# A change to a kernel

A Trainium2 kernel in raw Bass. Each change is traced through the code before it is run; then its result is given, and at the end why.

## The inputs

The reference program's inputs, by name, type and shape:

~~~text
x: float32 [16, 224, 512]
ctx_1024: float32 [16, 750, 512]
L0_attn_wq: float32 [512, 512]
L0_attn_aq: float32 [16, 512]
L0_attn_bq: float32 [512, 16]
L0_attn_wk: float32 [512, 512]
L0_attn_ak: float32 [16, 512]
L0_attn_bk: float32 [512, 16]
L0_attn_wv: float32 [512, 512]
L0_attn_av: float32 [16, 512]
L0_attn_bv: float32 [512, 16]
L0_attn_wo: float32 [512, 512]
L0_attn_ao: float32 [16, 512]
L0_attn_bo: float32 [512, 16]
L0_xattn_sa_wq: float32 [512, 512]
L0_xattn_sa_bq: float32 [512]
L0_xattn_sa_wk: float32 [512, 512]
L0_xattn_sa_bk: float32 [512]
L0_xattn_sa_wv: float32 [512, 512]
L0_xattn_sa_bv: float32 [512]
L0_xattn_ln1_g: float32 [512]
L0_xattn_ln1_b: float32 [512]
L0_xattn_ca_wq: float32 [512, 512]
L0_xattn_ca_bq: float32 [512]
L0_xattn_ca_wk: float32 [512, 512]
L0_xattn_ca_bk: float32 [512]
L0_xattn_ca_wv: float32 [512, 512]
L0_xattn_ca_bv: float32 [512]
L0_xattn_ln2_g: float32 [512]
L0_xattn_ln2_b: float32 [512]
L0_xattn_fc1_w: float32 [512, 2048]
L0_xattn_fc1_b: float32 [2048]
L0_xattn_fc2_w: float32 [2048, 512]
L0_xattn_fc2_b: float32 [512]
L0_xattn_ln3_g: float32 [512]
L0_xattn_ln3_b: float32 [512]
L0_ffn_w1: float32 [2048, 512]
L0_ffn_b1: float32 [2048]
L0_ffn_w2: float32 [512, 2048]
L0_ffn_b2: float32 [512]
~~~

## The kernel

This version passes the check below. Parts that the changes do not touch are left out, as marked.

~~~python
from contextlib import ExitStack
import math
import concourse.bass as bass
from concourse import mybir
ALU = mybir.AluOpType
ACT = mybir.ActivationFunctionType
AX = mybir.AxisListType
F32 = mybir.dt.float32
F16 = mybir.dt.float16
BF16 = mybir.dt.bfloat16
P = 128
D = 512
DC = D // P
T = 224
HD = 32
GH = P // HD
G = D // P
TILES = (0, T - P)
S_X, S_WEIGHT = 4.0, 16.0
S_STACK = S_X * S_WEIGHT
S_ACT = 16.0
# ... lines 22 to 24 left out
S_QK = S_STACK * S_STACK
ROOT = math.sqrt(HD)
EXP_SCALE = 1.0 / (S_QK * ROOT)
# ... lines 28 to 31 left out
VW = 2 * HD + 1
ST_RING = 3
FF = 2048
KC_CROSS = 125
KT_PAD = 752
# ... lines 37 to 81 left out
def wait(eng, sem, value):
    if not isinstance(value, int) or value > 0:
        eng.wait_ge(sem, value)
def wait_apart(eng, sem, value, passed):
    wait(eng, sem, value)
# ... lines 87 to 91 left out
class WeightSplit:
    RING, PS_RING = 4, 3
    def __init__(self, sem, pieces, loras, stage, ab, ps):
        self.pieces, self.loras, self.stage, self.ab, self.ps = pieces, loras, stage, ab, ps
# ... lines 96 to 98 left out
    def bank(self, n):
        return self.ps[:, 2 * (n % self.PS_RING):2 * (n % self.PS_RING) + 2, :]
    def sync(self, sp):
        for n, (src, _, _) in enumerate(self.pieces):
# ... lines 103 to 105 left out
    def tensor(self, pe):
        pe.wait_ge(self.ab_loaded, 32 * len(self.loras))
        for n in range(len(self.pieces)):
            if n >= self.PS_RING:
                pe.wait_ge(self.merged, n - self.PS_RING + 1)
            for c in range(2):
                at = (n % 2 * 2 + c) * P
                last = pe.matmul(self.bank(n)[:, c, :], self.ab[:, n // 2, 0, at:at + P], self.ab[:, n // 2, 1, :],
                                 start=True, stop=True)
            last.then_inc(self.lora_full, 1)
    def scalar_start(self, act):
        for n, lora in enumerate(self.loras):
            for k in range(2):
                act.dma_start(self.ab[:, n, k, :], lora[k]).then_inc(self.ab_loaded, 16)
    def scalar(self, act):
        for n, (_, hi, _) in enumerate(self.pieces):
            act.wait_ge(self.merged, n + 1)
            act.mul(hi, self.stage[:, n % self.RING], S_WEIGHT).then_inc(self.w_hi_done, 1)
    def vector(self, dve):
        def low(n):
# ... lines 126 to 129 left out
        for n in range(len(self.pieces)):
# ... lines 131 to 133 left out
            dve.scalar_tensor_tensor(stage, self.bank(n), 1.0 / 16, stage, ALU.mult, ALU.add).then_inc(self.merged, 1)
            if n:
                low(n - 1)
        low(len(self.pieces) - 1)
class Preparation:
    def __init__(self, sem, small, pieces, memory, sums):
# ... lines 140 to 149 left out
        for k, (kind, *_) in enumerate(pieces):
# ... lines 151 to 199 left out
    def vector(self, dve, m):
# ... lines 201 to 203 left out
        if self.pieces[k][0] == "sum":
            column = self.pieces[k][2]
            dve.wait_ge(self.loaded[k % 2], self.loads[k % 2][k // 2] + 16)
            dve.tensor_reduce(self.sums[:, column:column + 1], self.rows[:, k % 2, :], AX.X, ALU.add,
                              apply_absolute_value=True).then_inc(self.summed, 1)
        elif self.pieces[k][0] == "mean" and self.pieces[k][1] == 3:
            dve.wait_ge(self.sums_in, 16)
            sums = self.rows.rearrange("p s n -> p (s n)").rearrange("p (k w i) -> p w k i", w=2, i=8)
            dve.tensor_reduce(self.inverse, sums, AX.XY, ALU.add).then_inc(self.mean_step, 1)
# ... lines 213 to 217 left out
    def gpsimd(self, pool, m):
# ... lines 219 to 224 left out
        wait(pool, self.stored[place], self.stores[place][k // 2])
# ... lines 226 to 241 left out
class Memory:
    def __init__(self, nc, st):
        def sb(name, shape, dt=F32):
            return st.enter_context(nc.sbuf_tensor(f"at_{name}", shape, dt))
        self.sb = sb
        first, second = self.first, self.second = sb("w_first", [P, 8192]), sb("w_second", [P, 6144])
        early, prep, masks = sb("early", [P, 4096]), sb("prep", [P, 4096]), sb("masks", [P, 4 * KT_PAD])
        stacks, values = self.stacks_flat, self.values_flat = sb("stacks", [P, 6 * 1792], F16), sb("values", [P, 6 * 520], F16)
        self.early, self.prep, self.masks = early, prep, masks
        def halves(space, cols):
            return [space[:, n * cols * 2:(n + 1) * cols * 2].bitcast(F16).rearrange("p (c n) -> p c n", c=DC)
                    for n in range(2)]
        self.weights = [halves(first, 2048), halves(second, 1536), halves(first, 1536)]
        self.stage = early[:, :].rearrange("p (r c n) -> p r c n", r=4, c=2)
        self.ab = prep[0:16, :].rearrange("p (n k m) -> p n k m", n=4, k=2)
        self.c_rows = early[:, 0:3072].rearrange("p (c d) -> p c d", d=D)
        self.x_parts = early[0:T // 2, 3072:4096].bitcast(F16).rearrange("p (t i d) -> p t i d", i=2, t=2)
        self.c_parts = prep[:, 0:3072].bitcast(F16).rearrange("p (c i d) -> p c i d", i=2, d=D)
        small = masks[:, :].bitcast(F16)
        self.ot = small[:, 0:1792].rearrange("p (i c t) -> p i c t", i=2, c=DC)
        self.mask_eye = small[:, 1792:1920]
        self.mask_q = small[:, 1920:2144]
        self.mask_k = small[0:T // 2, 2368:2816].rearrange("p (c k) -> p c k", c=2)
        self.ct = [space.bitcast(F16).rearrange("p (i c k) -> p i c k", i=2, c=DC)
                   for space in (masks[:, 0:4 * KT_PAD], second[:, 0:4 * KT_PAD])]
        self.x_rows, self.x_res = sb("x_rows", [P, 2, 2, D]), sb("x_res", [P, 2, 2, D])
        self.xt_flat, self.proj_flat = sb("xt", [P, 1792]), sb("proj", [P, 2048])
        self.xt = self.xt_flat[:, :].bitcast(F16).rearrange("p (b i c t) -> p b i c t", b=2, i=2, c=DC)
        self.proj = self.proj_flat[:, 0:1948].bitcast(F16).rearrange("p (g n) -> p g n", g=2)
        def stack(flat, keys):
            return flat[0:97].rearrange("p (h n) -> p h n", h=GH, n=T + keys)
        def value(flat, chunk, chunks):
            return flat[0:chunk].rearrange("p (c h v) -> p c h v", c=chunks, h=GH)
        self.stacks = [stack(stacks[:, s * 1792:(s + 1) * 1792], T) for s in range(6)]
        self.values = [value(values[:, s * 520:(s + 1) * 520], T // 2, 2) for s in range(6)]
        self.cross_stacks = [stack(flat, 6 * KC_CROSS) for flat in (
            first[:, 6144:8092].bitcast(F16), second[:, 3008:4956].bitcast(F16),
            stacks[:, 3896:7792], stacks[:, 0:3896])]
        self.cross_values = [value(flat, KC_CROSS, 6) for flat in (
# ... lines 281 to 286 stand in the diff
        self.o_sum = sb("o_sum", [P, 2, GH, HD])
        self.rden = sb("rden", [P, 2, 2, GH])
        self.o = self.o_flat[:, :].rearrange("p (b t d) -> p b t d", b=2, t=2)
        self.yn_flat = sb("yn", [P, 2 * D])
        self.z, self.yn, self.y = sb("z", [P, 2, D]), self.yn_flat[:, :].rearrange("p (t d) -> p t d", t=2), sb("y", [P, 2, D])
        self.mx = [sb("mx", [P, 6, 2, GH]), sb("mx_cross", [P, 4, 2, GH])]
        self.mrow = sb("mrow", [GH, 2, T], F16)
        self.stats, self.mv = sb("stats", [P, 2, 6]), sb("mv", [P, 2, 2])
        self.ve, self.rstd = sb("ve", [P, 2]), sb("rstd", [P, 2])
        self.neghalf = sb("neghalf", [P, 2])
        self.ident = sb("ident", [P, P])
        self.v_bias, self.gain, self.shift = sb("v_bias", [P, D]), sb("gain", [P, D]), sb("shift", [P, D])
        self.b2_row = sb("b2_row", [P, D])
# ... lines 300 to 305 stand in the diff
        self.number, self.jobs = {}, []
        self.full_index, self.hi_index, self.free_index = {}, {}, {}
    def take_bank(self, layer, job):
        self.number[job] = len(self.jobs)
        self.jobs.append((layer, job))
    def add(self, layer, job, moved_out, split):
        self.take_bank(layer, job)
        self.full_index[job] = len(self.full_index)
        if moved_out:
            self.free_index[job] = len(self.free_index)
        if split:
            self.hi_index[job] = len(self.hi_index)
    def bank(self, *job):
        return self.number[job] % 2
    def bank_released(self, *job):
        if self.number[job] < 2:
            return None
        layer, last = self.jobs[self.number[job] - 2]
        return layer.released(*last)
class Signals:
    def __init__(self, sem):
        self.x_rows_in = [sem("x_rows_in0"), sem("x_rows_in1")]
        self.x_res_in = [sem("x_res_in0"), sem("x_res_in1")]
        self.proj_full, self.proj_hi, self.proj_free = sem("proj_full"), sem("proj_hi"), sem("proj_free")
        self.spilled = [sem("spilled0"), sem("spilled1")]
        self.stacked = [sem("stacked0"), sem("stacked1")]
        self.mrow_in = [sem("mrow_in0"), sem("mrow_in1")]
        self.qk_full, self.max_done = sem("qk_full"), sem("max_done")
        self.st_full, self.exp_done, self.lo_done, self.pv_done = (
            sem("st_full"), sem("exp_done"), sem("lo_done"), sem("pv_done"))
        self.pv_evac, self.rden_done, self.osum_done, self.o_done = (
            sem("pv_evac"), sem("rden_done"), sem("osum_done"), sem("o_done"))
        self.stats_done, self.mv_done = sem("stats_done"), sem("mv_done")
        self.ve_done, self.rstd_done = sem("ve_done"), sem("rstd_done")
        self.yn_done, self.stored = sem("yn_done"), sem("stored")
        self.w_in, self.z_done, self.res_done = sem("w_in"), sem("z_done"), sem("res_done")
        self.yg_done, self.y_done = sem("yg_done"), sem("y_done")
        self.v_bias_in, self.gain_in = sem("v_bias_in"), sem("gain_in")
# ... lines 344 to 349 left out
class Attention:
    STACK_DMAS = 4
    def __init__(self, nc, signals, index, tag, mem, jobs, x_in, kv_in, x_out, w, biases, norm, before):
        self.index, self.tag, self.mem, self.jobs, self.before = index, tag, mem, jobs, before
        self.x_in, self.kv_in, self.x_out, self.w, self.biases, self.norm = x_in, kv_in, x_out, w, biases, norm
        self.NB = x_in.shape[0]
        self.b0, self.b_end = index * self.NB, (index + 1) * self.NB
        self.cross, self.causal = kv_in is not None, before is None
        self.has_wo = self.causal
        self.KT = kv_in.shape[1] if self.cross else T
        self.NCH = 6 if self.cross else 2
        self.KC = self.KT // self.NCH
# ... lines 362 to 364 left out
        self.P_COLS = T + P if self.causal else 2 * T
# ... lines 366 to 368 left out
        self.stacks, self.values = (mem.cross_stacks, mem.cross_values) if self.cross else (mem.stacks, mem.values)
        self.RING = len(self.stacks)
        self.tile0, self.pair0 = (0, 0) if before is None else (before.tile_end, before.pair_end)
        self.tile_end = self.tile0 + G * self.NB * self.QTILES
        self.pair_end = self.pair0 + G * self.NB * self.PAIRS
        sb = mem.sb
        self.mx, self.mrow = mem.mx[1 if self.cross else 0], mem.mrow
        self.stats, self.mv, self.ve, self.rstd = mem.stats, mem.mv, mem.ve, mem.rstd
        self.spill = nc.dram_tensor(f"{tag}_spill", [2, P, 2 * T + 2 * self.KT], F16).ap()
        s = signals
        if biases is not None:
            self.b_cols, self.b_cols_done = sb(f"{tag}_b_cols", [P, 2, G]), s.b_cols_done
# ... lines 381 to 383 left out
        self.qk_full, self.max_done = s.qk_full, s.max_done
        self.st_full, self.exp_done, self.lo_done, self.pv_done = s.st_full, s.exp_done, s.lo_done, s.pv_done
# ... lines 386 to 399 left out
        else:
            self.UNIT_JOBS, self.LAST_K, self.LAST_V = ["qk", "v0"], "qk", "v0"
            self.HALVED = ["qk", "v0", "y0", "y1"]
            self.IN_JOBS = ["x0", "x1"]
        self.OUT_JOBS = ["ot0", "ot1", "y0", "y1"] if self.has_wo else []
        self.UNSPLIT_JOBS = ["y0", "y1"] if self.cross else ["y0", "y1", "row"]
        self.ALL_JOBS = ([] if self.cross else self.IN_JOBS) + self.OUT_JOBS + self.UNIT_JOBS + ["row"]
        self.full_index, self.hi_index, self.free_index = jobs.full_index, jobs.hi_index, jobs.free_index
    def index_job(self, kind, b, g, n):
        if kind in self.ALL_JOBS and n != "first half":
            self.jobs.add(self, (kind, b, g), not self.by_scalar(kind), kind not in self.UNSPLIT_JOBS)
    def halves_of(self, kind, b, g):
        if kind in self.HALVED:
            yield self, kind, b, g, "first half"
        yield self, kind, b, g, 0
    def inputs(self, b):
        return [(self, kind, self.b0 + b, 0, 0) for kind in self.IN_JOBS]
    def unit(self, u):
        b, g = self.b0 + u // G, u % G
        for kind in self.UNIT_JOBS:
            yield from self.halves_of(kind, b, g)
            if kind == self.LAST_K:
                yield self, "spill", b, g, 0
        yield self, "stack", b, g, 0
    def maxima(self, u):
        return [(self, "max", self.b0 + u // G, u % G, n) for n in range(self.QTILES)]
    def no(self, b, g, per_unit, n):
        return (G * b + g) * per_unit + n
    def tile(self, b, g, n):
        return self.tile0 + (G * (b - self.b0) + g) * self.QTILES + n
    def pair(self, b, g, n):
        return self.pair0 + (G * (b - self.b0) + g) * self.PAIRS + n
    def place(self, b, g):
        return (G * b + g) % self.RING
    def back(self, b, batches):
        return self if b - batches >= self.b0 else self.before
    def qs(self, b, g):
        return self.stacks[self.place(b, g)][:, :, 0:T]
    def ks(self, b, g):
# ... lines 439 to 446 stand in the diff
        if self.by_scalar(kind):
            return self.proj_hi, self.hi_index[kind, b, g] + 1
        return self.proj_free, self.free_index[kind, b, g] + 1
    def inputs_in(self, b, kind):
        if not self.cross:
            return [self.released("x1", b, 0)]
        turn = (b - self.b0) // 2 + 1
        return [(self.xt_in[b % 2], 32 * turn) if kind == "q" else (self.ct_in[b % 2], 96 * turn)]
    def projected(self, b):
        return max(self.full_index[kind, b, G - 1] + 1 for kind in self.UNIT_JOBS)
    def first_stacked(self, b, g):
        return min((self.full_index[kind, b, g], kind) for kind in self.UNIT_JOBS if kind[0] in "qk")[1]
    def first_projected(self, b, g):
        return min((self.full_index[kind, b, g], kind) for kind in self.UNIT_JOBS)[1]
    def last_projected(self):
        return max(self.full_index[kind, self.b_end - 1, G - 1] + 1 for kind in self.UNIT_JOBS)
    def all_projected(self, b, g):
        return max(self.free_index[kind, b, g] + 1 for kind in self.UNIT_JOBS if kind[0] in "qk")
    def stack_count(self, b, g, own):
        return 16 * self.STACK_DMAS * ((G * b + g) // 2 + own)
    def destination(self, kind, b, g, part):
        mem, KC, NCH, KT = self.mem, self.KC, self.NCH, self.KT
        if kind in ("x0", "x1"):
            k = int(kind[1])
            return mem.xt[:, b % 2, part, 2 * k:2 * k + 2, :], P, 2 * T, dict(c=2)
        if kind in ("ot0", "ot1"):
            k = int(kind[2])
            return mem.ot[:, part, 2 * k:2 * k + 2, :], P, 2 * T, dict(c=2)
        proj = mem.proj[:, g % 2, 0:2 * T + 2 * KT]
        q_at, k_at = ((T + KT, T), (0, 2 * T + KT))[part]
        if kind == "qk":
            quarters = proj.rearrange("p (w n) -> p w n", n=T)
            return quarters[:, 2:0:-1, :] if part == 0 else quarters[:, 0:4:3, :], P, 2 * T, dict(c=2)
        if kind == "q":
            return proj[:, q_at:q_at + T], P, T, None
        if kind[0] == "k":
            n = KT // 2
# ... lines 484 to 486 left out
        cols = slice(0, HD) if part == 0 else slice(HD + 1, VW)
        return self.vs(b, g)[:, c0:c1, :, cols], KC, (c1 - c0) * P, dict(c=c1 - c0, h=GH)
    def source(self, kind, b, g, bank):
        _, parts, n, dims = self.destination(kind, b, g, 0)
        ps = self.mem.ps_proj[0:parts, bank, 0:n]
        if dims is None:
            return ps
        if "h" in dims:
            return ps.rearrange("p (c h t) -> p c h t", **dims)
        return ps.rearrange("p (c t) -> p c t", **dims)
    def job_scale(self, kind):
        return S_X if kind[0] in "xo" else 1.0
    def parts_of(self, kind, b, g, bank):
        hi, lo, ps = self.destination(kind, b, g, 0)[0], self.destination(kind, b, g, 1)[0], self.source(kind, b, g, bank)
        if self.biases is None or kind[0] not in "qk":
            return [(hi, lo, ps, None)]
        if kind == "qk":
            return [(hi[:, i, :], lo[:, i, :], ps[:, i, :], self.b_cols[:, i, g:g + 1]) for i in range(2)]
        which = 0 if kind == "q" else 1
        return [(hi, lo, ps, self.b_cols[:, which, g:g + 1])]
    def o_view(self, g, c0, c1):
        return self.mem.o_raw[:, g % 2, :, :].rearrange("p t (h v) -> p t h v", h=GH)[:, :, :, c0:c1]
    def sync(self, sp, kind, b, g, n):
        mem, before = self.mem, self.before
        if kind == "load":
# ... lines 512 to 517 left out
            for t, q0 in enumerate(TILES):
# ... lines 519 to 521 left out
        elif kind == "load c":
            if b == self.b0:
                sp.wait_ge(self.rows_clear, 1)
            wait(sp, self.c_split, 3 * (b - self.b0 - 1) + n + 1 if b > self.b0 else 0)
# ... lines 526 to 529 left out
            else:
                for c in (4, 5):
                    n_rows = min(P, self.KT - c * P)
                    sp.dma_start(mem.c_rows[0:n_rows, c, :], rows[c * P:c * P + n_rows, :]).then_inc(self.c_rows_in[n], 16)
        elif self.cross and kind in ("x0", "x1"):
# ... lines 535 to 541 left out
        elif self.cross and kind in self.IN_JOBS:
# ... lines 543 to 552 left out
        elif kind == "residual":
# ... lines 554 to 559 left out
            for t, q0 in enumerate(TILES):
                sp.dma_start(mem.x_res[:, b % 2, t, :], self.x_in[b - self.b0, q0:q0 + P, :]).then_inc(self.x_res_in[b % 2], 16)
        elif kind == "spill":
            sp.wait_ge(self.proj_free, self.all_projected(b, g))
            wait(sp, self.stacked[g % 2], self.stack_count(b, g, 0))
            sp.dma_start(self.spill[g % 2], mem.proj[:, g % 2, 0:2 * T + 2 * self.KT]).then_inc(self.spilled[g % 2], 16)
        elif kind == "stack":
            sp.wait_ge(self.spilled[g % 2], 16 * ((G * b + g) // 2 + 1))
            width = T + self.KT
            heads, to = self.spill[g % 2].rearrange("(h d) n -> d h n", d=HD), self.stacks[self.place(b, g)]
# ... lines 570 to 574 left out
        elif kind == "row":
            sp.wait_ge(*self.released(kind, b, g))
            sp.dma_start(self.qs(b, g)[96:97], self.mrow[:, g % 2, :]).then_inc(self.mrow_in[g % 2], 16)
# ... lines 578 to 596 left out
    def transposes(self, pe, bank, n, tiles):
        for rows, chunks, at in tiles:
            for c in range(chunks):
                k = rows.shape[0]
                last = pe.transpose(self.mem.ps_proj[:, bank, c * n + at:c * n + at + k],
                                    rows[:, c * P:(c + 1) * P], self.mem.ident[0:k, 0:k])
        return last
    def split_product(self, pe, out, left, right, halves=(0, 1)):
        for c in range(DC):
            if c // (DC // 2) in halves:
                for n, (i, j) in enumerate(((0, 0), (0, 1), (1, 0))):
# ... lines 608 to 610 left out
    def project(self, pe, kind, b, g, bank, n, halves):
        mem, w, KC, KT = self.mem, self.w_part, self.KC, self.KT
        xt = mem.xt[:, b % 2]
        kvt = mem.ct[b % 2] if self.cross else xt
        if kind[0] == "v":
# ... lines 616 to 618 left out
            if kind in self.HALVED:
                wanted = wanted[:len(wanted) // 2] if n == "first half" else wanted[len(wanted) // 2:]
            for c_ in wanted:
                out = mem.ps_proj[0:KC, bank, (c_ - c0) * P:(c_ - c0 + 1) * P]
                last = self.split_product(pe, out, lambda i, c: kvt[:, i, c, c_ * KC:(c_ + 1) * KC],
                                          lambda j, c: w[j][:, c, col:col + P])
            return last
        wanted = {"q": [(0, xt, 0, T, 0)], "k0": [(D, kvt, 0, KT // 2, 0)], "k1": [(D, kvt, KT // 2, KT // 2, 0)],
                  "qk": [(0, xt, 0, T, 0), (D, xt, 0, T, T)]}[kind]
        parts = halves
        if kind == "qk":
            wanted, parts = [wanted[i] for i in halves], (0, 1)
        for w0, rows, t0, nt, at in wanted:
            col = w0 + g * P
            out = mem.ps_proj[:, bank, at:at + nt]
# ... lines 634 to 636 left out
    def tensor(self, pe, kind, b, g, n):
        mem, QTILES, HALF = self.mem, self.QTILES, self.HALF
        KC, KT, NCH = self.KC, self.KT, self.NCH
        if kind in self.ALL_JOBS:
            bank = self.jobs.bank(kind, b, g)
            halves = (0, 1) if kind not in self.HALVED else (0,) if n == "first half" else (1,)
            if 0 in halves:
                bank_released = self.jobs.bank_released(kind, b, g)
                if bank_released is not None:
                    pe.wait_ge(*bank_released)
            if kind in ("x0", "x1"):
                if kind == "x0":
                    pe.wait_ge(self.x_rows_in[b % 2], 32 * (b // 2 + 1))
                c0 = 2 * int(kind[1]) * P
                last = self.transposes(pe, bank, T, [(mem.x_rows[:, b % 2, t, c0:c0 + 2 * P], 2, q0)
                                                     for t, q0 in enumerate(TILES)])
            elif kind in ("ot0", "ot1"):
                pe.wait_ge(self.o_done, self.no(b, G - 1, 1, 1))
                c0 = 2 * int(kind[2]) * P
                last = self.transposes(pe, bank, T, [(mem.o[:, b % 2, t, c0:c0 + 2 * P], 2, q0)
                                                     for t, q0 in enumerate(TILES)])
            elif kind == "row":
                pe.wait_ge(self.max_done, self.tile(b, g, QTILES))
                rows = self.MAX_ROWS
                for t, q0 in enumerate(self.MAX_TILES[0:2]):
                    last = pe.transpose(mem.ps_proj[0:GH, bank, q0:q0 + rows], self.mx[0:rows, self.place(b, g), t, :],
                                        mem.ident[0:rows, 0:rows])
            elif kind in ("y0", "y1"):
                if b == self.b0:
                    pe.wait_ge(self.first_weights.w_lo_done, 8)
                pe.wait_ge(self.proj_free, self.free_index["ot1", b, 0] + 1)
                q0 = TILES[int(kind[1])]
                last = self.split_product(pe, mem.ps_proj[:, bank, :], lambda i, c: mem.ot[:, i, c, q0:q0 + P],
                                          lambda j, c: self.w_part[j][:, c, 3 * D:4 * D], halves=halves)
            else:
                if b == self.b0 and g == 0 and 0 in halves and kind == self.first_projected(b, g):
                    if self.causal:
                        pe.wait_ge(self.first_weights.w_lo_done, 6)
                    else:
                        pe.wait_ge(self.w_in, 32 * self.index)
                for inputs in self.inputs_in(b, kind):
                    pe.wait_ge(*inputs)
                last = self.project(pe, kind, b, g, bank, n, halves)
            if 1 in halves:
                last.then_inc(self.proj_full, 1)
        elif kind == "max":
# ... lines 683 to 695 stand in the diff
                out = mem.ps_qk[0:rows, n % 2, 0:2 * T].rearrange("p (t k) -> p t k", t=2)
                if self.causal and b == self.b0 and g == 0 and n < 2:
                    pe.matmul(out[:, 0, T // 2:T], mem.mask_eye[:, 0:rows], mem.mask_q[:, T // 2:T], start=True, stop=True)
                for t, q0 in enumerate(self.MAX_TILES[0:2]):
                    last = pe.matmul(out[:, t, 0:keys[t]], qs[0:96, n, q0:q0 + rows], ks[0:96, n, 0:keys[t]],
                                     start=True, stop=not self.causal)
                    if self.causal:
                        last = pe.matmul(out[:, t, q0:q0 + rows], mem.mask_eye[:, 0:rows], mem.mask_q[:, 0:rows],
                                         start=False, stop=True)
            last.then_inc(self.qk_full, 1)
        elif kind == "scores":
            qs, ks = self.qs(b, g), self.ks(b, g)
            if n == 0:
# ... lines 709 to 720 stand in the diff
                last = pe.matmul(late[:, P - KC:P], ks[:, h, KC:T], qs[:, h, KC:T], start=False, stop=True)
# ... lines 722 to 728 stand in the diff
            vs = self.vs(b, g)
            if n % HALF == 0:
                wait(pe, self.pv_evac, self.no(b, g, 2, n // HALF))
            if n == 0:
                pe.wait_ge(self.proj_free, self.free_index[self.LAST_V, b, g] + 1)
            pe.wait_ge(self.lo_done, self.pair(b, g, n + 1))
            h, c0 = n // (NCH // 2), 2 * (n % (NCH // 2))
            for c in (c0, c0 + 1):
                for t, q0 in enumerate(TILES):
                    at = (c - c0) * T + q0
                    if self.causal and c == 1:
                        if t == 0:
                            continue
                        at = T
                    both = [(mem.p_hi[0:KC, n % 4, at:at + P], VW), (mem.p_lo[0:KC, n % 4, at:at + P], HD + 1)]
                    for k, (left, cols) in enumerate(both if c == 0 else both[::-1]):
                        at_h = h % 2 * VW
                        last = pe.matmul(mem.ps_pv[:, t, at_h:at_h + cols], left, vs[:, c, h, 0:cols],
                                         start=n % HALF == 0 and c == 0 and t == 0 and k == 0,
                                         stop=n % HALF == HALF - 1 and c == NCH - 1 and t == 1 and k == 1)
            last.then_inc(self.pv_done, 1)
    def scalar(self, act, kind, b, g, n):
        mem, HALF = self.mem, self.HALF
        if n == "first half":
            return
        if kind in self.ALL_JOBS and self.by_scalar(kind):
            act.wait_ge(self.proj_full, self.full_index[kind, b, g] + 1)
            wait(act, self.mrow_in[g % 2], 16 * ((G * b + g) // 2))
            act.activation(self.mrow[:, g % 2, :], mem.ps_proj[0:GH, self.jobs.bank(kind, b, g), 0:T], ACT.Copy, bias=LIFT,
                           scale=-1.0 / S_QK).then_inc(self.proj_hi, 1)
        elif kind in self.ALL_JOBS and kind not in self.UNSPLIT_JOBS:
            if kind[0] in "qk" and kind == self.first_stacked(b, g):
                wait(act, self.spilled[g % 2], 16 * ((G * b + g) // 2))
            act.wait_ge(self.proj_full, self.full_index[kind, b, g] + 1)
            for hi, _, ps, bias in self.parts_of(kind, b, g, self.jobs.bank(kind, b, g)):
                if bias is None:
                    last = act.mul(hi, ps, self.job_scale(kind))
                else:
                    if b == self.b0 and g == 0:
                        act.wait_ge(self.b_cols_done, self.index)
                    last = act.activation(hi, ps, ACT.Identity, bias=bias)
            last.then_inc(self.proj_hi, 1)
        elif kind == "scores":
# ... lines 772 to 780 stand in the diff
                wait(act, self.osum_done, self.no(b, g, 1, -1))
                wait(act, self.rden_done, self.no(b, g, 1, -1))
            act.copy(mem.o_raw[:, g % 2, :, 2 * VW * n:2 * VW * (n + 1)], mem.ps_pv).then_inc(self.pv_evac, 1)
    def vector(self, dve, kind, b, g, n):
        mem, before = self.mem, self.before
        if n == "first half":
            return
        if kind in self.ALL_JOBS and not self.by_scalar(kind):
            bank = self.jobs.bank(kind, b, g)
            if kind[0] == "y":
                t = int(kind[1])
                dve.wait_ge(self.proj_full, self.full_index[kind, b, g] + 1)
                if t == 0:
                    wait(dve, self.yn_done, 2 * b)
                    dve.wait_ge(self.x_res_in[b % 2], 32 * (b // 2 + 1))
                dve.scalar_tensor_tensor(mem.z[:, t, :], mem.ps_proj[:, bank, :], 1.0 / S_STACK, mem.x_res[:, b % 2, t, :],
                                         ALU.mult, ALU.add).then_inc(self.proj_free, 1)
            elif kind == "row":
                dve.wait_ge(self.proj_full, self.full_index[kind, b, g] + 1)
                wait(dve, self.mrow_in[g % 2], 16 * ((G * b + g) // 2))
                dve.tensor_scalar(self.mrow[:, g % 2, :], mem.ps_proj[0:GH, bank, 0:T], -1.0 / S_QK, LIFT,
                                  ALU.mult, ALU.add).then_inc(self.proj_free, 1)
            else:
                dve.wait_ge(self.proj_hi, self.hi_index[kind, b, g] + 1)
                for hi, lo, ps, bias in self.parts_of(kind, b, g, bank):
                    if bias is None:
                        last = dve.scalar_tensor_tensor(lo, ps, self.job_scale(kind), hi, ALU.mult, ALU.subtract)
                    else:
                        last = dve.scalar_tensor_tensor(lo, ps, bias, hi, ALU.add, ALU.subtract)
                last.then_inc(self.proj_free, 1)
        elif kind == "max":
            dve.wait_ge(self.qk_full, self.tile(b, g, n + 1))
# ... lines 813 to 819 stand in the diff
                dve.tensor_reduce(self.mx[0:rows, at, :, n], mem.ps_qk[0:rows, n % 2, 0:2 * T].rearrange("p (t k) -> p t k", t=2),
                                  AX.X, ALU.max).then_inc(self.max_done, 1)
# ... lines 822 to 828 stand in the diff
            wait(dve, self.o_done, self.no(b, g, 1, -1))
            dve.reciprocal(mem.rden[:, g % 2, :, :].unsqueeze(3), self.o_view(g, HD, HD + 1)).then_inc(self.rden_done, 1)
        elif kind == "norm":
            if self.has_wo:
                dve.wait_ge(self.proj_free, self.free_index["y1", b, 0] + 1)
            else:
                dve.wait_ge(self.z_done, b - self.NB + 1)
            for t in range(2):
                dve.bn_stats(self.stats[:, t, :], mem.z[:, t, :]).then_inc(self.stats_done, 1)
            wait(dve, self.yn_done, 2 * b)
            dve.wait_ge(self.stats_done, 2 * b + 2)
            for t in range(2):
                dve.bn_aggr(self.mv[:, t, :], self.stats[:, t, :]).then_inc(self.mv_done, 1)
        elif kind == "set slot":
            if g >= 2:
                dve.wait_ge(self.pv_done, before.pair_end)
            elif g == 1 or n == 1:
                dve.wait_ge(self.proj_full, before.last_projected())
            if n == 0:
                dve.memset(self.ks(b, g)[96:97], S_QK).then_inc(self.slots_set, 1)
            else:
                dve.memset(self.vs(b, g)[:, :, :, HD:HD + 1], S_STACK).then_inc(self.slots_set, 1)
        elif kind == "clear rows":
            dve.memset(mem.c_rows[96:P, 5, :], 0.0).then_inc(self.rows_clear, 1)
        elif kind == "apply":
            dve.wait_ge(self.rstd_done, b + 1)
            if self.norm is None:
                wait(dve, self.stored, 32 * b)
            else:
                wait(dve, self.y_done, b - self.NB)
            for t in range(2):
                dve.tensor_scalar((mem.y if self.norm is None else mem.yn)[:, t, :], mem.z[:, t, :], self.mv[:, t, 0:1],
                                  self.rstd[:, t:t + 1], ALU.subtract, ALU.mult).then_inc(self.yn_done, 1)
    def gpsimd(self, pool, kind, b, g, n):
        mem, at = self.mem, b - self.b0
        if kind == "split x":
            pool.wait_ge(self.x_rows_in[b % 2], 32 * (b // 2 + 1))
            if at >= 1:
# ... lines 867 to 886 left out
        elif kind == "evacuate" and n == 1:
            u = G * b + g
            pool.wait_ge(self.pv_evac, self.no(b, g, 2, 2))
            wait(pool, self.o_done, u)
# ... lines 891 to 910 left out
            if g == G - 1 and not self.has_wo:
                pool.wait_ge(self.o_done, u + 1)
                pool.wait_ge(self.res_done, b - self.NB + 1)
                wait(pool, self.yn_done, 2 * b)
# ... lines 915 to 921 left out
        elif kind == "apply" and self.norm is not None:
# ... lines 923 to 925 left out
            wait(pool, self.stored, 32 * b)
# ... lines 927 to 931 left out
class FeedForward:
    ROWS = 2 * P
    FC, FB = FF // P, FF // 512
    def __init__(self, sem, mem, jobs, cross, x_in, x_skip, x_out, fc1, fc2, bit1, bit2, bit_biases, norm, b1_cols, b2_in,
                 w_mean):
        self.mem, self.jobs, self.cross = mem, jobs, cross
# ... lines 938 to 940 left out
        self.last = self.NB - 1
# ... lines 942 to 963 left out
        self.counts, self.at, self.g_index = dict.fromkeys(self.STEPS, 0), {}, {}
    def views(self, mem):
# ... lines 966 to 968 left out
        self.f1 = [[mem.early[:, 1024 * q:1024 * q + 1024].bitcast(F16).rearrange("p (c n) -> p c n", c=DC)
# ... lines 970 to 989 left out
        at = 0
# ... lines 991 to 1003 left out
    def step(self, b):
        def of(kind, at, tiles=(0, 1), n=0):
            return self, kind, at, tiles, n
        now, late, later, soon = 0 <= b < self.NB, 0 <= b - 1 < self.NB, 0 <= b - 2 < self.NB, b + 1 < self.NB
        if 0 < b and soon:
            yield of("load", b + 1)
        for n in range(self.FC // 2):
# ... lines 1011 to 1017 left out
            if late and n < len(chain) and chain[n] is not None:
# ... lines 1019 to 1021 left out
            elif late and n == self.FC // 2 - 1:
# ... lines 1023 to 1026 left out
        for n in range(2 * self.FB + 1):
            if late and n < 2 * self.FB:
# ... lines 1029 to 1031 left out
            if late and n > 0:
# ... lines 1033 to 1040 left out
        if late:
# ... lines 1042 to 1102 left out
    def sync(self, sp, kind, b, tiles, n):
        cross = self.cross
# ... lines 1105 to 1112 left out
        elif kind == "f2 in":
            sp.wait_ge(cross.proj_full, cross.last_projected())
            sp.wait_ge(cross.pv_done, cross.pair(cross.b_end - 1, 2, 0))
# ... lines 1116 to 1150 left out
        elif kind == "hq in":
            for t in tiles:
                sp.wait_ge(self.h_dve, self.done("h_dve", "h_round", b, t))
                wait(sp, self.d_full, 2 * (b - 1) + t + 1 if b > 0 else 0)
# ... lines 1155 to 1159 left out
    def tensor(self, pe, kind, b, tiles, n):
        mem, ROWS, FB, FC = self.mem, self.ROWS, self.FB, self.FC
        if kind in self.F_JOBS:
            j, bank = self.F_JOBS.index(kind), self.jobs.bank(kind, b, 0)
            ps = mem.ps_proj[:, bank, :]
            if n == 0:
                pe.wait_ge(*self.jobs.bank_released(kind, b, 0))
            if j < 2:
                if j == 0:
                    pe.wait_ge(self.x_rows_in[b % 2], 32 * (b // 2 + 1))
                for t in range(2):
                    for c in range(2):
                        last = pe.transpose(ps[:, c * ROWS + t * P:c * ROWS + (t + 1) * P],
                                            self.x_rows[:, b % 2, t, (2 * j + c) * P:(2 * j + c + 1) * P], mem.ident[:, :])
            else:
# ... lines 1175 to 1180 left out
                out = ps[:, f * ROWS:(f + 1) * ROWS]
                for c in range(n % 2 * 2, n % 2 * 2 + 2):
                    for k, (w, x) in enumerate(((0, 0), (0, 1), (1, 0))):
# ... lines 1184 to 1187 left out
        elif kind in self.C0_PARTS or kind == "c1":
# ... lines 1189 to 1194 left out
            if t == 0 and chunks[0] == 0:
                if b == 0:
                    pe.wait_ge(self.cross.max_done, self.cross.tile_end)
# ... lines 1198 to 1200 left out
            for c in chunks:
                for k, (x, w) in enumerate(((0, 0), (0, 1), (1, 0))):
# ... lines 1203 to 1206 left out
        elif kind in self.G_JOBS:
            index, bank = self.g_index[kind, b, tiles[0]], self.g_bank(kind, b, tiles[0])
            if index == 0:
                pe.wait_ge(self.cross.lo_done, self.cross.pair_end)
            wait(pe, self.g_free, index - 1)
# ... lines 1212 to 1215 left out
            for c in range(DC):
                last = pe.matmul(mem.ps_g[:, bank, :], self.xqt[:, c, t * P:(t + 1) * P],
                                 self.w1[:, c, 512 * f:512 * (f + 1)], start=c == 0, stop=c == DC - 1)
            last.then_inc(self.g_full, 1)
        elif kind in ("d0", "d1"):
# ... lines 1221 to 1225 left out
            wait(pe, self.z2_done, 2 * b + t - 1)
# ... lines 1227 to 1230 left out
    def scalar(self, act, kind, b, tiles, n):
        mem, ROWS, FB = self.mem, self.ROWS, self.FB
        if kind[0] == "f" and kind[1] != "x" and n < 3:
            return
        if kind in self.F_JOBS:
            j, number = self.F_JOBS.index(kind), self.f_number(kind, b)
            src = mem.ps_proj[:, self.jobs.bank(kind, b, 0), :]
            act.wait_ge(self.f_full, number + 1)
            wait(act, self.f_lo, number - 1)
            if j < 2:
                act.activation(self.full[:, j % 2, :], src, ACT.Copy, scale=S_ACT)
                act.activation(self.xt[:, 0, 2 * j:2 * j + 2, :], src.rearrange("p (c t) -> p c t", c=2), ACT.Copy,
                               scale=S_ACT).then_inc(self.f_free, 1)
            else:
                for f in range(2):
                    cols, chunk = slice(f * ROWS, (f + 1) * ROWS), 2 * (j - 2) + f
                    bias = self.b1_cols[:, chunk:chunk + 1]
                    act.activation(self.full[:, j % 2, cols], src[:, cols], ACT.Relu, bias=bias, scale=RESPLIT)
                    last = act.activation(self.ht[:, 0, chunk, :], src[:, cols], ACT.Relu, bias=bias, scale=RESPLIT)
                last.then_inc(self.f_free, 1)
        elif kind == "x5":
            act.wait_ge(self.x_dve, self.done("x_dve", "apply5", b, tiles[0]))
            for t in tiles:
                wait(act, self.xqt_in[t], 16 * b)
# ... lines 1255 to 1257 left out
        elif kind[0:4] == "gelu":
# ... lines 1259 to 1263 left out
            wait(act, self.hqt_in[t], 16 * b if k % FB == 0 else 0)
# ... lines 1265 to 1281 left out
    def scales(self, dve, which, chain, first, pool_chain, pool_count, columns, tiles):
        at = slice(tiles[0], tiles[-1] + 1)
        ms, rms, peak, clipped, inverse, to_int, to_real = (a[:, which, at] for a in (
            self.ms, self.rms, self.peak, self.clipped, self.inverse, self.to_int, self.to_real))
        self.link(dve, dve.tensor_reduce(ms, self.square_sum[:, which, at, 0:columns], AX.X, ALU.add), chain, first + 1)
# ... lines 1287 to 1293 left out
    def vector(self, dve, kind, b, tiles, n):
        mem, FB, z = self.mem, self.FB, self.z
# ... lines 1296 to 1324 left out
        elif kind == "apply5":
            dve.wait_ge(self.x_pool, self.done("x_pool", "norm5", b, tiles[0]))
            if b < self.last:
                wait(dve, self.z2_done, 2 * b)
            self.link(dve, self.normalize(dve, self.x5(b), z, 1, tiles), self.x_dve, self.done("x_dve", kind, b, tiles[0]))
        elif kind == "x5":
            at = slice(tiles[0], tiles[-1] + 1)
            self.link(dve, dve.tensor_reduce(self.peak[:, 0, at], self.x5(b)[:, at, :], AX.X, ALU.max,
# ... lines 1333 to 1343 left out
        elif kind in self.G_JOBS:
            k, t = int(kind[1]), tiles[0]
            cols = slice(512 * (k % FB), 512 * (k % FB + 1))
# ... lines 1347 to 1349 left out
            dve.scalar_tensor_tensor(self.hg[t][:, cols], mem.ps_g[:, self.g_bank(kind, b, t), :], self.to_real[:, 0, t:t + 1],
                                     self.bb1[:, cols], ALU.mult, ALU.add).then_inc(self.g_free, 1)
        elif kind[0:4] == "gelu":
            k, t = int(kind[4]), tiles[0]
            dve.wait_ge(self.gelu_done, 2 * FB * b + k + 1)
            dve.tensor_reduce(self.top[:, t, k % FB:k % FB + 1], self.hg[t][:, 512 * (k % FB):512 * (k % FB + 1)], AX.X,
                              ALU.max, apply_absolute_value=True).then_inc(self.h_dve, 1)
        elif kind == "h_scale":
# ... lines 1358 to 1360 left out
            self.link(dve, dve.tensor_reduce(self.peak[:, 1, at], self.top[:, at, :], AX.X, ALU.max), self.h_dve, first + 1)
# ... lines 1362 to 1380 left out
        elif kind == "apply6":
            dve.wait_ge(self.y_pool, self.done("y_pool", "last", b, tiles[0]))
            wait(dve, self.stored, 32 * b)
            self.normalize(dve, self.y, self.z2, 2, tiles).then_inc(self.y_dve, 1)
    def root(self, pool, which, chain, first, tiles):
        at = slice(tiles[0], tiles[-1] + 1)
# ... lines 1387 to 1391 left out
        mem, at, t0 = self.mem, slice(tiles[0], tiles[-1] + 1) if tiles else None, tiles[0] if tiles else None
# ... lines 1393 to 1432 left out
def pipeline(nc, sems, x, ctx, x1, x2, x3, out, attn, loras, sa_parts, sa_bias, ln1, ca_parts, ca_bias, ln2, f1_parts, fc1_b,
             f2_parts, fc2_b, ln3, w1, bit1_b, w2, bit2_b, prep, sums):
    st = ExitStack()
    def sem(name):
        return sems.enter_context(nc.semaphore(f"at_{name}"))
    with st:
        mem, jobs, signals = Memory(nc, st), Jobs(), Signals(sem)
        causal = Attention(nc, signals, 0, "causal", mem, jobs, x, None, x1, attn, None, None, None)
        own = Attention(nc, signals, 1, "self", mem, jobs, x1, None, x2, sa_parts, sa_bias, ln1, causal)
        cross = Attention(nc, signals, 2, "cross", mem, jobs, x2, ctx, x3, ca_parts, ca_bias, ln2, own)
        layers, NB = [causal, own, cross], x.shape[0]
        pieces = []
        for n, d in enumerate(attn):
# ... lines 1446 to 1449 left out
        preparation = Preparation(sem, lambda name, shape: mem.sb(name, shape)[:, :], prep, mem.prep, sums)
        masks_clear, const_pool, const_dve = sem("masks_clear"), sem("const_pool"), sem("const_dve")
        b_cols_in, b_cols_done, b2_in = signals.b_cols_in, signals.b_cols_done, sem("b2_in")
        b1_cols = mem.sb("b1_cols", [P, FF // P])
# ... lines 1454 to 1459 left out
        def step(layer, b, g):
# ... lines 1461 to 1467 left out
            for token in table.order[g]:
                kind, n = token.rstrip("0123456789"), token[len(token.rstrip("0123456789")):]
                part, n = 0, int(n or 0)
                if token[:-1] in table.HALVED:
                    token, part = token[:-1], "first half" if token[-1] == "a" else 0
                if kind == "S":
                    at, what = resolve(b, g + (0 if n >= layer.AHEAD else 1)), ("scores", n)
# ... lines 1475 to 1484 left out
                elif token in layer.IN_JOBS:
                    late = layer.cross and g == 0
                    at, what = None if late and b == layer.b0 else resolve(b + (1 if late else 2)), (token, part)
# ... lines 1488 to 1510 left out
        def start():
# ... lines 1512 to 1528 left out
            for n in range(causal.AHEAD):
                yield causal, "scores", 0, 0, n
        def spread(work, among):
            for n, event in enumerate(among):
                yield from work[n * len(work) // len(among):(n + 1) * len(work) // len(among)]
                yield event
        def change():
# ... lines 1536 to 1550 left out
            early = cross.inputs(0) + list(cross.unit(0)) + list(cross.unit(1))
            yield from spread(early, rest)
# ... lines 1553 to 1565 left out
            for n in range(cross.AHEAD):
                yield cross, "scores", b0, 0, n
        def turnover():
# ... lines 1569 to 1575 left out
            at = [n for n, event in enumerate(events) if event[1] == "c0 part 0"][0]
            first, rest = [of("fx0", 0, 0, 1), of("fx1", 0, 0, 1)] + events[:at], events[at:]
            steps = [list(step(cross, last, g)) for g in (1, 2, 3)]
            rows = [n for n, event in enumerate(steps[1]) if event[1] == "row"][0]
# ... lines 1580 to 1609 left out
        last = cross.b_end - 1
# ... lines 1611 to 1623 left out
        block = st.enter_context(nc.Block())
# ... lines 1625 to 1669 left out
        def _(dve):
            for slot in mem.stacks:
                dve.memset(slot[96:97, :, T:], S_QK)
            for n, slot in enumerate(mem.values):
# ... lines 1674 to 1711 left out
def decoder_layer(nc, x, ctx, attn, loras, sa, sa_bias, ln1, ca, ca_bias, ln2, fc1, fc1_b, fc2, fc2_b, ln3,
# ... lines 1713 to 1718 left out
    sa_parts, ca_parts, f2_parts = ([scratch(f"{n}_{part}", [P, cols]) for part in ("hi", "lo")]
                                    for n, cols in (("sa", DC * 3 * D), ("ca", DC * 3 * D), ("f2", FF // P * D)))
# ... lines 1721 to 1724 left out
    for mats, parts in ((sa, sa_parts), (ca, ca_parts)):
        for n, m in enumerate(mats):
# ... lines 1727 to 1737 left out
    for which, (m, to) in enumerate(((in_rows(bit1), w1), (in_rows(bit2), w2))):
        for k in range(8):
            c, cols = (k // 4 * 2, slice(512 * (k % 4), 512 * (k % 4 + 1))) if which == 0 else (2 * k, slice(0, D))
            add.append(("sum", m[:, c:c + 2, cols], 8 * which + k))
            round_.append(("round", m[:, c:c + 2, cols], which, to[:, c:c + 2, cols]))
# ... lines 1743 to 1778 left out
~~~

## The check

Each version is built for the chip and then run in the instruction-level simulator with its race detector on. The run must end, and the outputs must be finite and agree with the reference within bounds. A version can fail by a data race, a semaphore race, a deadlock, NaN or inf, wrong values, a read of memory that it has not written, or a refusal by the build. The simulator fills memory that was never written with NaN and refuses most reads of bytes that still belong to an earlier tile.

## Change 1, to the kernel above

~~~diff
--- before.py
+++ after.py
@@ -281,6 +281,7 @@
             second[:, 4956:5736].bitcast(F16), prep[:, 3072:3852].bitcast(F16),
             values[:, 1560:3120], values[:, 0:1560])]
         self.p_flat, self.o_raw_flat, self.o_flat = sb("p", [P, 1792]), sb("o_raw", [P, 2048]), sb("o", [P, 2048])
+        self.p_full = [stacks[:, n:n + 4 * T].bitcast(F32) for n in (7792, 8688, 9584)] + [sb("p_full", [P, 2 * T])[:, :]]
         self.p_hi, self.p_lo = (self.p_flat[:, n * 896:(n + 1) * 896].bitcast(F16).rearrange("p (r t) -> p r t", r=4)
                                 for n in range(2))
         self.o_raw = self.o_raw_flat[:, 0:1040].rearrange("p (g t v) -> p g t v", g=2, t=2)
@@ -300,6 +301,9 @@
         ps = st.enter_context(nc.psum_tensor("at_ps", [P, 8, 512], F32))
         self.ps_proj, self.ps_qk, self.ps_st, self.ps_lora = ps[:, 0:2, :], ps[:, 2:4, :], ps[:, 4:7, :], ps[:, 2:8, :]
         self.ps_c, self.ps_g, self.ps_d = ps[:, 2:4, :], ps[:, 4:6, :], ps[:, 6:8, :]
+        self.cross_qk = [half.rearrange("p (k n) -> p k n", k=3) for half in (
+            ps[:, 2:5, :].rearrange("p b n -> p (b n)")[:, 768 * n:768 * (n + 1)] for n in range(2))]
+        self.cross_st = ps[:, 5:7, :]
         self.ps_pv = ps[:, 7, 0:2 * 2 * VW].rearrange("p (t v) -> p t v", t=2)
 class Jobs:
     def __init__(self):
@@ -439,8 +443,19 @@
         return self.stacks[self.place(b, g)][:, :, T:]
     def vs(self, b, g):
         return self.values[self.place(b, g)]
-    def st_bank(self, b, g, n):
-        return self.pair(b, g, n) % ST_RING
+    def st(self, b, g, n):
+        if self.cross:
+            return self.mem.cross_st[0:self.KC, self.pair(b, g, n) % 2, 0:self.P_COLS]
+        return self.mem.ps_st[0:self.KC, self.pair(b, g, n) % ST_RING, 0:self.P_COLS]
+    def st_released(self, b, g, n):
+        pair = self.pair(b, g, n)
+        if not self.cross:
+            return self.lo_done, pair - ST_RING + 1
+        return (self.exp_done, pair - 1) if pair - self.pair0 >= 2 else (self.lo_done, self.pair0)
+    def exps(self, b, g, n):
+        return self.mem.p_full[self.pair(b, g, n) % 4][0:self.KC, :] if self.cross else self.st(b, g, n)
+    def qk(self, b, g, n):
+        return self.mem.cross_qk[self.tile(b, g, n) % 2][:, :, 0:self.KT // 3]
     def by_scalar(self, kind):
         return self.cross and kind == "row"
     def released(self, kind, b, g):
@@ -683,13 +698,17 @@
             qs, ks = self.qs(b, g), self.ks(b, g)
             if n == 0:
                 pe.wait_ge(self.stacked[g % 2], self.stack_count(b, g, 1))
-            if self.cross or n == 0 and g == 0 and b == self.b0:
-                wait(pe, self.max_done, self.tile(b, g, n))
+            if n == 0 and g == 0 and b == self.b0:
+                wait(pe, self.max_done, self.tile0)
+                if self.cross:
+                    pe.wait_ge(self.lo_done, self.pair0)
             if self.cross:
+                if self.tile(b, g, n) - self.tile0 >= 2:
+                    pe.wait_ge(self.max_done, self.tile(b, g, n) - 1)
                 h, t = n // 2, n % 2
-                for half in range(2):
-                    last = pe.matmul(mem.ps_qk[:, half, 0:KT // 2], qs[0:96, h, TILES[t]:TILES[t] + P],
-                                     ks[0:96, h, half * KT // 2:(half + 1) * KT // 2], start=True, stop=True)
+                for k in range(3):
+                    last = pe.matmul(self.qk(b, g, n)[:, k, :], qs[0:96, h, TILES[t]:TILES[t] + P],
+                                     ks[0:96, h, k * KT // 3:(k + 1) * KT // 3], start=True, stop=True)
             else:
                 wait(pe, self.max_done, self.tile(b, g, n) - 1)
                 rows, keys = self.MAX_ROWS, (T // 2 if self.causal else T, T)
@@ -709,12 +728,11 @@
                 pe.wait_ge(self.mrow_in[g % 2], 16 * ((G * b + g) // 2 + 1))
                 if self.cross and b == self.b0:
                     pe.wait_ge(self.slots_set, 2 * g + 2)
-            m = self.pair(b, g, n)
-            wait(pe, self.lo_done, m - ST_RING + 1)
-            bank = self.st_bank(b, g, n)
+            wait(pe, *self.st_released(b, g, n))
+            st = self.st(b, g, n)
             h, c0 = n // (NCH // 2), 2 * (n % (NCH // 2))
             if self.causal:
-                early, late = mem.ps_st[0:KC, bank, 0:T], mem.ps_st[0:KC, bank, T:T + P]
+                early, late = st[:, 0:T], st[:, T:T + P]
                 pe.matmul(early, ks[:, h, 0:KC], qs[:, h, 0:T], start=True, stop=False)
                 pe.matmul(early[:, 0:KC], mem.mask_eye[0:KC, 0:KC], mem.mask_k[:, 0, 0:KC], start=False, stop=True)
                 pe.matmul(late, mem.mask_eye[0:KC, 0:KC], mem.mask_k[:, 1, T - P:T], start=True, stop=False)
@@ -722,7 +740,7 @@
             else:
                 for c in (c0, c0 + 1):
                     at = (c - c0) * T
-                    last = pe.matmul(mem.ps_st[0:KC, bank, at:at + T], ks[:, h, c * KC:(c + 1) * KC], qs[:, h, 0:T],
+                    last = pe.matmul(st[:, at:at + T], ks[:, h, c * KC:(c + 1) * KC], qs[:, h, 0:T],
                                      start=True, stop=True)
             last.then_inc(self.st_full, 1)
         elif kind == "values":
@@ -772,9 +790,9 @@
             m = self.pair(b, g, n)
             act.wait_ge(self.st_full, m + 1)
             wait(act, self.pv_done, m - 3)
-            scores = mem.ps_st[0:self.KC, self.st_bank(b, g, n), 0:self.P_COLS]
+            scores = self.st(b, g, n)
             act.activation(mem.p_hi[0:self.KC, n % 4, 0:self.P_COLS], scores, ACT.Exp, scale=EXP_SCALE)
-            act.activation(scores, scores, ACT.Exp, scale=EXP_SCALE).then_inc(self.exp_done, 1)
+            act.activation(self.exps(b, g, n), scores, ACT.Exp, scale=EXP_SCALE).then_inc(self.exp_done, 1)
         elif kind == "evacuate":
             act.wait_ge(self.pv_done, self.pair(b, g, HALF * (n + 1)))
             if n == 0:
@@ -813,7 +831,7 @@
             at = self.place(b, g)
             if self.cross:
                 h, t = n // 2, n % 2
-                dve.tensor_reduce(self.mx[:, at, t, h:h + 1], mem.ps_qk[:, :, 0:self.KT // 2], AX.XY, ALU.max
+                dve.tensor_reduce(self.mx[:, at, t, h:h + 1], self.qk(b, g, n), AX.XY, ALU.max
                                   ).then_inc(self.max_done, 1)
             else:
                 rows = self.MAX_ROWS
@@ -822,7 +840,7 @@
         elif kind == "scores":
             dve.wait_ge(self.exp_done, self.pair(b, g, n + 1))
             cols = slice(0, self.P_COLS)
-            dve.tensor_tensor(mem.p_lo[0:self.KC, n % 4, cols], mem.ps_st[0:self.KC, self.st_bank(b, g, n), cols],
+            dve.tensor_tensor(mem.p_lo[0:self.KC, n % 4, cols], self.exps(b, g, n)[:, cols],
                               mem.p_hi[0:self.KC, n % 4, cols], ALU.subtract).then_inc(self.lo_done, 1)
         elif kind == "evacuate" and n == 1:
             dve.wait_ge(self.pv_evac, self.no(b, g, 2, 2))
~~~

### Trace

1. The hunks in order.
   - Memory: `p_full`, four F32 buffers. Three are bitcasts of `stacks` at 7792, 8688 and 9584; one is a new [P, 448] buffer.
   - Memory: `cross_qk`, two 768-column halves of PSUM banks 2 to 4, and `cross_st`, banks 5 and 6.
   - Helpers `st`, `st_released`, `exps` and `qk`.
   - PE `max`: first-tile wait on `lo_done`, later waits `max_done >= tile - 1`, three matmuls instead of two.
   - PE `scores`: destination and release wait come from the helpers.
   - ACT `scores`: the second Exp goes to `exps`.
   - DVE `max` reads `self.qk`; DVE `scores` reads `exps`.

2. Shapes. KT is 6 * 125 = 750, so KT // 3 = 250. Each half is viewed as k=3 by 256 columns, and 0:250 is taken. Matmul outputs of 250 fp32 start at flat columns 0, 256, 512 (half 0) and 768, 1024, 1280 (half 1). None straddles a multiple of 512, so each matmul stays in one bank. The reduce input [128, 3, 250] over XY gives one value per row, and the destination column is unchanged.

3. `p_full` geometry. 4 * T = 896 F16 columns become 448 F32, which equals P_COLS = 2 * T for cross. The last alias ends at 9584 + 896 = 10480, inside 10752. Cross stacks take 0:3896 and 3896:7792, so the aliases start exactly at their end. Byte offset 7792 * 2 = 15584 is divisible by 4. The DVE subtract then has F32 and F16 SBUF inputs, both starting at partition 0, which is legal.

4. Could the aliases still hold live own-layer data? Own slots 4 and 5 occupy 7168:10752 and are read by PE in own max and scores. The first cross Exp waits `st_full >= pair0 + 1`. That cross score waited `(self.lo_done, self.pair0)`, so every own score matmul has been consumed. Own maxima precede their own `row`, hence their own scores. No own reader remains. Whether FeedForward views place anything in the `stacks` tail is in left-out lines and stays open.

5. `p_full` ring. Pair m writes place m % 4, last read by DVE for pair m - 4. ACT runs `wait(act, self.pv_done, m - 3)`, so values of pair m - 4 are complete, and these waited `lo_done` for that pair. For relative pairs 0 to 3 there is no earlier cross reader; for pair 4, `pv_done` covers pair 0. That ring is ordered on the first, middle and last trips.

6. `cross_st` ring of two. Relative pairs 0 and 1 wait `lo_done >= pair0`, which frees banks 5 and 6 from own's three-bank ring. Relative pair 2 waits `exp_done >= pair - 1`, which covers pair - 2. ACT is the only reader and its two Exps are in FIFO order, with the increment on the second. Bank 5 or 6 is then free whichever parity pair0 has. DVE no longer reads ST for cross, so dropping `lo_done` here is sound.

7. Entry to cross maxima. Tile 0 waits `max_done >= tile0` and `lo_done >= pair0`, covering banks 2, 3 and also 4, which own scores used. Could the new `lo_done` wait hang, if PE issues this maximum before own's last scores? The order inside `change()` is left out at exactly that place, so no cycle can be shown.

8. Exit to FeedForward. `ps_c` (banks 2, 3) waits `self.cross.max_done, self.cross.tile_end`. `ps_g` (banks 4, 5) waits `cross.lo_done >= pair_end`; the last unit's scores needed `mrow_in`, and the row needed all that unit's `max_done`, so DVE reads of bank 4 are finished too.

9. Space. The visible buffers total about 208,570 bytes before the change, of which the large ones are first 32768, second 24576, early and prep 32768, masks 12032, stacks 21504, values 6240, x buffers 16384, xt 7168, proj 8192, p 7168, o_raw and o 16384, yn, z and y 12288, biases 8192. The new buffer adds 448 * 4 = 1792, giving about 210,362 against about 212,800 if the 16 KiB scratch is reserved. That leaves about 2,400 bytes for the small hidden buffers, such as column biases and scales. The full total cannot be formed, and no overflow is shown.

10. Maxima ring, run by hand. Take tile0 even; an odd start only swaps the halves.
    - Relative tile 0 writes flat 0:250 and 256:506 in bank 2, and 512:762 in bank 3.
    - Relative tile 1 writes 768:1018 in bank 3, then 1024:1274 and 1280:1530 in bank 4.
    - The test `self.tile(b, g, n) - self.tile0 >= 2` is false for tile 1, so PE adds no wait after tile 0's `qk_full` increment.
    - Tile 2 waits `max_done >= tile - 1`, meaning tiles 0 and 1's predecessor only: tile 0 is reduced and tile 1 may be under reduction.

    By bytes, reads and writes never meet: tile n overwrites only tile n - 2, whose reduction is done.

11. By bank the result differs. DVE waits `self.qk_full, self.tile(b, g, n + 1)` and then reduces tile 0, reading bank 3 columns 0:250 on 128 partitions. PE is free to write tile 1's first piece into bank 3 columns 256:506, same partitions. For the next pair, tile 2's third piece enters bank 3 while DVE may be reading tile 1's first piece there. Middle tiles repeat this for neighbouring tiles within a unit, and the last tile of a unit overlaps its predecessor likewise. The Trainium skill's PSUM page states that a TensorE write and a VectorE read in one bank and quadrant collide even at disjoint columns, and must be guarded by bank.

12. Does any removed wait account for this? The old cross branch ran `wait(pe, self.max_done, self.tile(b, g, n))` for every tile, so PE never touched banks 2 and 3 during a reduction. The own layer uses `n % 2` as a whole bank, so its one-tile lead is bank-clean. Only the new 1.5-bank halves share a bank. A has-written clear in bank 3 does no harm, since every piece is a single matmul with `start=True, stop=True`.

13. Weighing. The rings of `p_full`, `cross_st` and the handovers close. The open items (the place of first maxima in `change()`, FeedForward views, small space) rest on unseen lines. The shown fault is the bank 3 overlap between PE and DVE from cross relative tile 1 onward, with nothing ordering the two. The forecast is a data race reported as a PSUM bank conflict. If only byte overlap were checked, this version would likely run clean with right values.

Verdict before the run: it fails with a data race (chance of passing: 39 in 100).

### Result

The version failed with a data race.

~~~text
PsumBankConflict: PSUM bank conflict (core 0): DVE READ(at_ps) and the earlier PE WRITE(at_ps) both use PSUM bank 3, partitions 0-31, and nothing orders them: the earlier instruction is PE instruction #14080 and engine DVE is only synchronized with PE instructions through #14073.
Prior Instruction I-20998 :  PE Matmult out=[dt.float32@at_ps_set+1792:[[4096, 128], [1, 250]]] in=[dt.float16@at_w_first_set+12512:[[16384, 96], [1, 250]], dt.float16@at_w_first_set+12384:[[16384, 96], [1, 128]]] start_tensor_calc=True stop_tensor_calc=True tile_size=(128, 128) tile_position=(0, 0) 
Current Instruction I-59494 : DVE TensorReduce wait:S[at_qk_full]>=513 out=[dt.float32@at_mx_cross_set:[[32, 128], [1, 1]]] in=[dt.float32@at_ps_set+1024:[[4096, 128], [256, 3], [1, 250]]] op=AluOpType.max axis=AxisListType.XY  update:S[at_max_done]++1
~~~

## Trying a fix

Step 11 found it: PE's offset 1792 is bank 3 column 256, relative tile 1's first piece; DVE's `at_qk_full]>=513` reduces tile 512, relative tile 0, from offset 1024 through bank 3. The bank 3 piece must come last, after the previous reduction; the other pieces may stay ahead.

~~~diff
--- before.py
+++ after.py
@@ -707,5 +707,8 @@
                     pe.wait_ge(self.max_done, self.tile(b, g, n) - 1)
                 h, t = n // 2, n % 2
-                for k in range(3):
+                order = (1, 2, 0) if self.tile(b, g, n) % 2 else (0, 1, 2)
+                for k in order:
+                    if k == order[-1]:
+                        wait(pe, self.max_done, self.tile(b, g, n))
                     last = pe.matmul(self.qk(b, g, n)[:, k, :], qs[0:96, h, TILES[t]:TILES[t] + P],
                                      ks[0:96, h, k * KT // 3:(k + 1) * KT // 3], start=True, stop=True)
~~~

Even tiles enter bank 3 with piece 2, odd ones with piece 0; both now wait until the previous tile is reduced. The other pieces keep to bank 2 or 4, released by tile n - 2. The old kernel waited for the same count even earlier, so a deadlock is unlikely, and the failing run already passed the entry wait. The main risk is a hidden clash of `p_full` with unseen FeedForward views. Chance of passing: 77 in 100.

The patched version passed the check.

The pass confirms that waiting for the previous reduction before the bank 3 piece removes the conflict; it was not run on a chip. "must come last" is too strong: waiting before piece 0 while it stood first would also cure, at the cost of more lead. The patch gives up overlap of that piece with the reduction. The older `tile - 1` wait is now covered by the previous tile's, and harmless. The forecast's `FeedForward` risk was a guess at left-out lines.

## Why change 1 failed

PSUM has to be guarded by bank and 32-partition quadrant, not by column: the checker judges so. On a chip, the Trainium skill's PSUM page says, a TensorE write and a VectorE read that overlap in time there raise an error status and give the reader mostly wrong data. Before the change, the wait for every earlier tile's reduction preceded both matmuls of each cross tile.

The trace in hindsight. Step 11 decided it, and step 12 rightly names what protected the earlier kernel, the per-tile `max_done` wait.

Steps 4, 7 and 9 rested on left-out lines: FeedForward's use of the `stacks` tail, the place of the first cross maximum in `change()`, and small hidden buffers. The patched version keeps `p_full` and the `lo_done >= pair0` wait, so the check meets no hang, space refusal or alias race there. Step 13's remark on a byte-only checker was not tested.

To carry over. When a PSUM ring is repacked into slots that are not whole banks, list the banks of each slot and check, for every bank and 32-partition quadrant that two slots share, that waits keep apart the accesses of any two of TensorE, ScalarE and VectorE, even where the columns are disjoint.
